# Embedding lookups, a feature-interaction layer and a three-layer tower for 2048 rows

A Trainium2 kernel in raw Bass, and a series of changes to it. Each change is traced through the code, then its result is given.

The batch of 2048 rows runs as 40 steps, eight half-chunks `n` of 256 rows with five units `g` each. Eight small tables are read by one-hot planes that the vector engine makes in `onehot` and the tensor engine multiplies in `pick_rows`; the other tables are gathered by indirect DMA into `e`. The scalar engine spreads `e` in `spread_e`, the tensor engine turns it into `win_bank`, the vector engine multiplies it with `x0` into `prod`, and `contract` sums the products in `z_bank`. Tower layers follow as jobs that `fill_t` writes to two `t_bank` banks and `empty` reads. Every engine runs its own in-order program, and counting semaphores such as `prod_made`, `hot_used`, `e_spread` and `ctx_split` order the shared buffers.

## The inputs

The reference program's inputs, by name, type and shape:

~~~text
dense_ctx: float32 [2048, 16]
ids: int32 [2048, 16]
tbl_0: float32 [12500, 16]
tbl_1: float32 [1250, 16]
tbl_2: float32 [1250, 16]
tbl_3: float32 [125000, 16]
tbl_4: float32 [1000, 16]
tbl_5: float32 [1250, 16]
tbl_6: float32 [12500, 16]
tbl_7: float32 [1000, 16]
tbl_8: float32 [12500, 16]
tbl_9: float32 [125000, 16]
tbl_10: float32 [1000, 16]
tbl_11: float32 [12500, 16]
tbl_12: float32 [1250, 16]
tbl_13: float32 [1000, 16]
tbl_14: float32 [125000, 16]
tbl_15: float32 [1000, 16]
r_x0: float32 [2048, 39, 16]
W_top1: float32 [272, 512]
b_top1: float32 [512]
W_top2: float32 [512, 256]
b_top2: float32 [256]
W_top3: float32 [256, 1]
L0_rec_w: float32 [16, 16, 16]
L0_rec_alpha: float32 [624, 16]
L0_rec_hv: float32 [16, 16, 1]
~~~

## The kernel

This version passes the check below.

~~~python
from contextlib import ExitStack
import concourse.bass as bass
from concourse import mybir
B, F, S, D, K = 2048, 39, 16, 16, 16
P = 128
HB = 256
NH = B // HB
CH = 2 * HB
NCH = B // CH
UNITS = 2 * ((F + 7) // 8)
BT = CH // P
NT = B // P
FT = (F + 7) // 8
HP = D // 2
QH = HP // 2
CW = 8
ZW = 2 * K
H1, H2 = 512, 256
VOCAB = [12500, 1250, 1250, 125000, 1000, 1250, 12500, 1000, 12500, 125000, 1000, 12500, 1250, 1000, 125000, 1000]
TP = 125
PACKS = [[5, 1, 2, 4], [7, 10, 13, 15]]
HOT = PACKS[0] + PACKS[1]
KT = {f: VOCAB[f] // TP for f in HOT}
KT_AT = {f: sum(KT[g] for g in HOT[:n]) for n, f in enumerate(HOT)}
KT_ALL = sum(KT.values())
PACK_K = [sum(KT[f] for f in pack) for pack in PACKS]
WIDEST = max(len(pack) for pack in PACKS)
SIZES = [(0, 3, 10), (3, 8, 8)]
assert all(KT[f] == size for lo, hi, size in SIZES for f in HOT[lo:hi])
SIZE_OF = {f: n for n, (lo, hi, _) in enumerate(SIZES) for f in HOT[lo:hi]}
UH = FT
FILL_OF = [0, 0, 1, 1, 2]
FILL_UNITS = [[0, 1], [2, 3], [4]]
X_TILES = 3
UNIT_TILE = [0, 0, 1, 1, 2]
LAST_UNIT = [1, 3, 4]
TILE_ROWS = [32, 32, 16]
X_ROWS = sum(TILE_ROWS)
NX = 4
NPROD = 3
NPLANE = 10
Y_TILES, QT = 4, 32
GATHERED = [[f for f in fs if f not in HOT] for fs in ([0, 1, 2, 3, 4, 5, 6], [7, 8, 9, 10, 11, 12, 13], [14, 15])]
FILL_PACK = [max([p for p, pack in enumerate(PACKS) for f in pack if f < top]) for top in (7, 14, 16)]
def _windows():
    found = []
    for ft in range(FT):
        fs = range(8 * ft, min(8 * ft + 8, F))
        found.append(next((base, inner) for base in range(S * D) for inner in range(4, 9)
                          if all(0 <= 256 * f // F - (base + 13 * (f % 8 // 2) + inner * (f % 2))
                                 and (256 * f + 255) // F - (base + 13 * (f % 8 // 2) + inner * (f % 2)) < CW
                                 for f in fs)))
    return found
WINDOWS = _windows()
def window_start(f):
    base, inner = WINDOWS[f // 8]
    return base + 13 * (f % 8 // 2) + inner * (f % 2)
EC = max(window_start(f) for f in range(8 * FT)) + CW
AT_IDENT, AT_H_MASK, AT_K_MASK, AT_ROW = 0, P, 3 * P, 3 * P + K
N_CONSTS = AT_ROW + len(SIZES)
STEPS = UH * NH
BEFORE = -1
PLANES = {BEFORE: [(0, 0, k) for k in range(max(KT[f] for f in PACKS[0]))],
          0: [(0, 1, k) for k in range(max(KT[f] for f in PACKS[1]))]}
for _c in range(1, NCH):
    for _p, _steps in [(0, range(2, 6)), (1, range(5, 9))] if _c == 1 else [(0, range(-1, 4)), (1, range(4, 8))]:
        for _k in range(max(KT[f] for f in PACKS[_p])):
            _at = 2 * UH * (_c - 1) + _steps[_k * len(_steps) // max(KT[f] for f in PACKS[_p])]
            PLANES.setdefault(_at, []).append((_c, _p, _k))
ALL_PLANES = [plane for s in sorted(PLANES) for plane in PLANES[s]]
PLANE_AT = {plane: n for n, plane in enumerate(ALL_PLANES)}
LAST_PLANE = {(c, p): max(k for (d, q, k) in ALL_PLANES if (d, q) == (c, p)) for c in range(NCH) for p in range(2)}
KEEPS = {}
for _s, _planes in sorted(PLANES.items()):
    for _c, _p, _k in _planes:
        if _k == LAST_PLANE[_c, _p] and _s != BEFORE:
            KEEPS.setdefault(_s + 2, []).append((_c, _p))
JOBS = {BEFORE: [("ids", 0, j) for j in range(len(HOT))]}
for _n in range(NH):
    for _t, _job in [(0, ("l1", _n, 0)), (1, ("l1", _n, 1)), (1, ("l1", _n, 2)), (2, ("l1", _n, 3)), (3, ("l2", _n, 0)),
                     (4, ("l2", _n, 1)), (5, ("l3", _n, 0))]:
        JOBS.setdefault(min(UH * (_n + 1) + _t, STEPS), []).append(_job)
for _s in range(STEPS):
    JOBS.get(_s, []).sort(key=lambda job: job[0] != "l3")
ALL_JOBS = [job for s in sorted(JOBS) for job in JOBS[s]]
JOB_AT = {job: n for n, job in enumerate(ALL_JOBS)}
IDS_REL = {}
for _c in range(1, NCH):
    for _j in range(len(HOT)):
        IDS_REL.setdefault(max(2 * UH * (_c - 1) - 6 + _j, 0) if _c > 1 else _j // 4, []).append((_c, _j))
CB = 8
CW1, CX = H1 // CB, B // CB
STACK_X = [0, 0, 0, 1, 1, 1, 2, 2]
def program(nc, t):
    fp32, bf16, fp16, i32 = mybir.dt.float32, mybir.dt.bfloat16, mybir.dt.float16, mybir.dt.int32
    ALU, ACT = mybir.AluOpType, mybir.ActivationFunctionType
    AX = mybir.AxisListType
    ctx = ExitStack()
    with ctx:
        def sb(name, shape, dt):
            return ctx.enter_context(nc.sbuf_tensor(name, shape, dt))
        def sem(name):
            return ctx.enter_context(nc.semaphore(name))
        banks = [ctx.enter_context(nc.psum_tensor(f"bank{n}", [P, 512], fp32)) for n in range(8)]
        win_bank, o_bank, z_bank, t_bank = banks[0:3], banks[3:5], banks[5], banks[6:8]
        consts = sb("consts", [P, N_CONSTS], fp32)
        ident = consts[:, AT_IDENT:AT_IDENT + P]
        h8_mask = consts[:, AT_H_MASK:AT_H_MASK + 2]
        h4_mask = sb("h4_mask", [P, 2], fp32)
        k_mask = consts[:, AT_K_MASK:AT_K_MASK + K]
        alpha = sb("alpha", [P, FT, K], fp32)
        row_of = sb("row_of", [P, len(SIZES)], fp32)
        id8 = sb("id8", [len(HOT), len(HOT)], fp32)
        alpha_r = sb("alpha_r", [P, 2, FT, K], fp32)
        alpha_p = sb("alpha_p", [P, FT, 3, K], bf16)
        w_hv = sb("w_hv", [P, 2, D + 1], fp32)
        v_dk = sb("v_dk", [P, 2, D], fp32)
        v_diag = sb("v_diag", [P, 2, 2 * P], fp32)
        m_w = sb("m_w", [P, UH, 2 * P], fp32)
        table = sb("table", [TP, KT_ALL, D], fp32)
        parts = sb("parts", [TP, KT_ALL, 3, D], bf16)
        ids_all = sb("ids_all", [P, NT, S], i32)
        ids_half = sb("ids_half", [len(HOT), B], fp16)
        pick = sb("pick", [len(HOT), len(HOT)], fp16)
        ids_b = sb("ids_b", [P, 2, len(HOT), CH], fp16)
        onehot = sb("onehot", [TP, NPLANE, WIDEST, CH], bf16)
        e = sb("e", [P, NT, EC], fp32)
        e_cols = sb("e_cols", [P, 2, 2, UH * P], fp32)
        x0 = sb("x0", [P, NX, HP * HB], fp32)
        warm = sb("warm", [P, 2], fp32)
        prod = sb("prod", [P, NPROD, HP * HB], fp32)
        spare = prod[:].rearrange("p a c -> p (a c)")
        n_win = FT * D // 2 * P // 2
        windows_c = spare[:, 0:n_win].bitcast(bf16).rearrange("p (g d c) -> p g d c", g=FT, d=D // 2)
        ab = spare[:, n_win:n_win + FT * P].rearrange("p (g c) -> p g c", g=FT)
        ab_t = spare[:, n_win + FT * P:n_win + 3 * FT * P].rearrange("p (s m) -> p s m", s=2)
        at_rest = n_win + 3 * FT * P
        rest = [spare[0:TP, at_rest + n * max(PACK_K) * D:at_rest + (n + 1) * max(PACK_K) * D].rearrange("p (k d) -> p k d", d=D)
                for n in range(2)]
        assert at_rest + 2 * max(PACK_K) * D <= NPROD * HP * HB
        tower = sb("tower", [P, 10 * HB], fp32)
        h1 = tower[:, 0:4 * HB].rearrange("p (a c) -> p a c", a=H1 // P)
        h2 = tower[:, 4 * HB:6 * HB].rearrange("p (a c) -> p a c", a=H2 // P)
        z_t = tower[:, 6 * HB:10 * HB].rearrange("p (n a c) -> p n a c", n=2, a=2)
        ids_hot = tower[0:len(HOT), 0:B].bitcast(i32)
        w1_ctx = sb("w1_ctx", [P, CW1 + CX], fp32)
        w1_ctx_rest = sb("w1_ctx_rest", [P, 2, CW1 + CX], fp32)
        w1_ctx_p = sb("w1_ctx_p", [P, 3, CW1 + CX], bf16)
        ctx_stack = sb("ctx_stack", [P, B], bf16)
        w1_stack = sb("w1_stack", [P, H1], bf16)
        ctx_low = sb("ctx_low", [D, B], bf16)
        w1_low = sb("w1_low", [D, H1], bf16)
        w1_z = sb("w1_z", [P, 2, H1], fp32)
        w2 = sb("w2", [P, H1 // P, H2], fp32)
        b_w3 = sb("b_w3", [P, (H1 + 2 * H2) // P], fp32)
        b1, b2, w3 = b_w3[:, 0:H1 // P], b_w3[:, H1 // P:(H1 + H2) // P], b_w3[:, (H1 + H2) // P:]
        w3_col = sb("w3_col", [P, H2 // P, QT], fp32)
        y_rows = sb("y_rows", [P, 2, HB // Y_TILES], fp32)
        in_ids = sem("in_ids")
        in_ids_0 = sem("in_ids_0")
        in_ids_hot = sem("in_ids_hot")
        in_row = sem("in_row")
        in_id8 = sem("in_id8")
        ids_stored = sem("ids_stored")
        in_ids_b = [sem(f"in_ids_b_{n}") for n in range(1, NCH)]
        ids_rel = sem("ids_rel")
        w3_cleared = sem("w3_cleared")
        w3_set = sem("w3_set")
        pick_made = sem("pick_made")
        in_h4 = sem("in_h4")
        in_consts = sem("in_consts")
        in_w_hv = sem("in_w_hv")
        in_alpha = sem("in_alpha")
        in_win = sem("in_win")
        in_table = [sem(f"in_table_{p}") for p in range(2)]
        in_tower = sem("in_tower")
        in_b_w3 = sem("in_b_w3")
        in_ctx = sem("in_ctx")
        in_x0 = [sem(f"in_x0_{slot}") for slot in range(NX)]
        gathered = [[sem(f"gathered_{n}_{j}") for j in range(3)] for n in range(NH)]
        ctx_split = sem("ctx_split")
        ctx_rest = sem("ctx_rest")
        ctx_stored = sem("ctx_stored")
        y_stored = [sem(f"y_stored_{n}") for n in range(2)]
        warm_set = sem("warm_set")
        ids_cast = sem("ids_cast")
        padded = sem("padded")
        v_made = sem("v_made")
        v_spread = sem("v_spread")
        alpha_split = sem("alpha_split")
        alpha_rest = sem("alpha_rest")
        table_split = sem("table_split")
        table_rest = sem("table_rest")
        ab_summed = sem("ab_summed")
        ab_kept = sem("ab_kept")
        ab_turned = sem("ab_turned")
        ab_t_kept = sem("ab_t_kept")
        m_summed = sem("m_summed")
        m_kept = sem("m_kept")
        hot_made = sem("hot_made")
        hot_used = sem("hot_used")
        rows_kept = sem("rows_kept")
        e_spread = sem("e_spread")
        win_turned = sem("win_turned")
        prod_made = sem("prod_made")
        z_summed = sem("z_summed")
        z_kept = sem("z_kept")
        t_filled = sem("t_filled")
        t_emptied = sem("t_emptied")
        N_TOWER_LOADS = 2 + 3 + 2 + 2
        block = ctx.enter_context(nc.Block())
        ab_bank, m_bank = [*win_bank, z_bank, z_bank], [win_bank[2], z_bank, win_bank[1]]
        ab_at, ab_t_at, in_bank = [0, 0, 0, 0, P], [P, P, P, 2 * P, 3 * P], [1, 2, 3, 5, 5]
        def fill_at(n, j):
            return 3 * n + j
        def pack_at(c, p):
            return 2 * c + p
        @block.sync
        def _(sp):
            def load_x0(tile):
                n, j = divmod(tile, X_TILES)
                row = n * X_ROWS + sum(TILE_ROWS[:j])
                if tile >= NX:
                    was_n, was_j = divmod(tile - NX, X_TILES)
                    sp.wait_ge(prod_made, was_n * UH + LAST_UNIT[was_j] + 1)
                sp.dma_start(x0[:, tile % NX, :], t["x0"][row:row + TILE_ROWS[j], :].unsqueeze(1).to_broadcast(
                    [TILE_ROWS[j], P // TILE_ROWS[j], HP * HB])).then_inc(in_x0[tile % NX], 16)
            def load_table(p):
                for f in PACKS[p]:
                    sp.dma_start(table[:, KT_AT[f]:KT_AT[f] + KT[f], :].rearrange("r k d -> r (k d)"),
                                 t[f"tbl_{f}"].rearrange("(r k) d -> r (k d)", r=TP)).then_inc(in_table[p], 16)
            ids = t["ids"].rearrange("(t p) f -> p t f", p=P)
            sp.dma_start(ids_all[:, 0:2, :], ids[:, 0:2, :]).then_inc(in_ids_0, 16)
            sp.dma_start(alpha[:], t["alpha"].rearrange("(g p) k -> p g k", p=P)).then_inc(in_alpha, 16)
            sp.dma_start(windows_c, t["windows_c"].bitcast(bf16)).then_inc(in_win, 16)
            load_table(0)
            sp.dma_start(ids_all[:, 2:, :], ids[:, 2:, :]).then_inc(in_ids, 16)
            for tile in range(2):
                load_x0(tile)
            load_table(1)
            for tile in range(2, NX):
                load_x0(tile)
            sp.wait_ge(ids_cast, 2)
            sp.dma_start(t["ids_half"][0:len(HOT), :], ids_half[:]).then_inc(ids_stored, 16)
            sp.dma_start(w1_ctx[:], t["w1_ctx"]).then_inc(in_ctx, 16)
            sp.dma_start(w1_z[:], t["w1_z"].rearrange("(a p) n -> p a n", p=P)).then_inc(in_tower, 16)
            sp.dma_start(b_w3[:], t["b_w3"]).then_inc(in_b_w3, 16)
            sp.dma_start(w2[:], t["w2"].rearrange("(a p) n -> p a n", p=P)).then_inc(in_tower, 16)
            def load_ids(c):
                if c > 1:
                    sp.wait_ge(hot_made, PLANE_AT[c - 2, 1, LAST_PLANE[c - 2, 1]] + 1)
                sp.dma_start(ids_b[:, c % 2, :, :], t["ids_half"][0:len(HOT), c * CH:(c + 1) * CH].unsqueeze(0).to_broadcast(
                    [P, len(HOT), CH])).then_inc(in_ids_b[c - 1], 16)
            def store_ctx_parts():
                sp.wait_ge(ctx_split, 3)
                for part in range(3):
                    sp.dma_start(t["w1_ctx_parts"][part].rearrange("r a c -> (r a) c"), w1_ctx_p[:, part, :]).then_inc(ctx_stored, 16)
            def load_ctx_stacks():
                sp.wait_ge(ctx_stored, 16 * 3)
                for part in range(3):
                    at = [n for n in range(8) if STACK_X[n] == part]
                    rows = t["w1_ctx_parts"][part]
                    sp.dma_start(ctx_stack[at[0] * D:(at[-1] + 1) * D, :].rearrange("p (a c) -> p a c", a=CB),
                                 rows[:, :, CW1:].unsqueeze(0).to_broadcast([len(at), D, CB, CX])).then_inc(in_tower, 16)
                rows = t["w1_ctx_parts"].rearrange("s r a c -> (s r) a c")[:, :, 0:CW1]
                sp.dma_start(w1_stack[0:6 * D, :].rearrange("p (a c) -> p a c", a=CB),
                             rows.unsqueeze(0).to_broadcast([2, 3 * D, CB, CW1])).then_inc(in_tower, 16)
                sp.dma_start(w1_stack[6 * D:, :].rearrange("p (a c) -> p a c", a=CB), rows[0:2 * D]).then_inc(in_tower, 16)
                low = t["w1_ctx_parts"][2]
                sp.dma_start(ctx_low[:].rearrange("p (a c) -> p a c", a=CB), low[:, :, CW1:]).then_inc(in_tower, 16)
                sp.dma_start(w1_low[:].rearrange("p (a c) -> p a c", a=CB), low[:, :, 0:CW1]).then_inc(in_tower, 16)
            def store_y(n):
                sp.wait_ge(t_emptied, JOB_AT["l3", n, 0] + 1)
                sp.dma_start(t["out"][n].rearrange("(q b) -> q b", q=Y_TILES), y_rows[0:P:QT, n % 2, :]).then_inc(y_stored[n % 2], 16)
            sp.wait_ge(ids_stored, 16)
            load_ids(1)
            for tile in range(NX, X_TILES * NH):
                load_x0(tile)
                if tile == NX:
                    store_ctx_parts()
                elif tile == NX + 1:
                    load_ctx_stacks()
                elif tile == NX + 2:
                    load_ids(2)
                elif tile == 10:
                    load_ids(3)
                if tile >= 4 * X_TILES and tile % X_TILES == 0:
                    store_y(tile // X_TILES - 4)
            for n in range(NH - 4, NH):
                store_y(n)
            for n in range(2):
                sp.wait_ge(y_stored[n], 16 * NH // 2)
        @block.gpsimd
        def _(pool):
            pool.wait_ge(in_ids_0, 16)
            for n in range(NH):
                if n == 1:
                    pool.wait_ge(in_ids, 16)
                for j in range(3):
                    for f in GATHERED[j]:
                        for tile in range(2 * n, 2 * n + 2):
                            nc.gpsimd.indirect_dma_start(
                                out=e[:, tile, f * D:(f + 1) * D], out_offset=None, in_=t[f"tbl_{f}"][:, :],
                                in_offset=bass.IndirectOffsetOnAxis(ap=ids_all[:, tile, f:f + 1], axis=0)
                            ).then_inc(gathered[n][j], 16)
        @block.vector
        def _(dve):
            def make_plane(c, p, k):
                pack, at = PACKS[p], len(PACKS[0]) * p
                hi = sum(KT[f] > k for f in pack)
                if k == 0 and c == 0:
                    dve.wait_ge(t_emptied, JOB_AT["ids", c, at + len(pack) - 1] + 1)
                elif k == 0:
                    dve.wait_ge(ids_rel, (c - 1) * len(HOT) + at + len(pack))
                n = PLANE_AT[c, p, k]
                if n >= NPLANE:
                    dve.wait_ge(hot_used, n - NPLANE + 1)
                nc.vector.tensor_scalar(onehot[:, n % NPLANE, 0:hi, :], ids_b[0:TP, c % 2, at:at + hi, :],
                                        float(k), None, ALU.is_equal).then_inc(hot_made, 1)
            def keep_rows(c, p):
                dve.wait_ge(hot_used, PLANE_AT[c, p, LAST_PLANE[c, p]] + 1)
                for i, f in enumerate(PACKS[p]):
                    src = o_bank[i // 2][:, i % 2 * BT * 3 * D:(i % 2 + 1) * BT * 3 * D].rearrange("p (b s d) -> p b d s", b=BT, s=3)
                    made = nc.vector.tensor_reduce(e[:, c * BT:(c + 1) * BT, f * D:(f + 1) * D], src, AX.X, ALU.add)
                made.then_inc(rows_kept, 1)
            def split_off(p, n):
                ks = slice(0, PACK_K[0]) if p == 0 else slice(PACK_K[0], KT_ALL)
                src = table[:, ks, :] if n == 0 else rest[0][:, 0:PACK_K[p], :]
                dve.wait_ge(table_split, 3 * p + n + 1)
                nc.vector.tensor_tensor(rest[n][:, 0:PACK_K[p], :], src, parts[:, ks, n, :], ALU.subtract).then_inc(table_rest, 1)
            nc.vector.memset(warm[:], 0.0).then_inc(warm_set, 1)
            nc.vector.memset(e[:, :, S * D:], 0.0).then_inc(padded, 1)
            nc.vector.memset(w3_col[:], 0.0).then_inc(w3_cleared, 1)
            dve.wait_ge(in_id8, 16)
            nc.vector.tensor_copy(pick[:], id8[:]).then_inc(pick_made, 1)
            dve.wait_ge(in_ids_hot, 16)
            nc.vector.tensor_scalar(ids_half[:, 0:CH], ids_hot[:, 0:CH], 2048.0, None, ALU.min).then_inc(ids_cast, 1)
            dve.wait_ge(in_alpha, 16)
            for n in range(3):
                src = alpha[:] if n == 0 else alpha_r[:, n - 1, :, :]
                if n > 0:
                    dve.wait_ge(alpha_rest, n)
                nc.vector.tensor_copy(alpha_p[:, :, n, :], src).then_inc(alpha_split, 1)
                if n < 2:
                    dve.wait_ge(alpha_split, n + 1)
                    nc.vector.tensor_tensor(alpha_r[:, n, :, :], src, alpha_p[:, :, n, :], ALU.subtract).then_inc(alpha_rest, 1)
            nc.vector.tensor_scalar(ids_half[:, CH:], ids_hot[:, CH:], 2048.0, None, ALU.min).then_inc(ids_cast, 1)
            for n, plane in enumerate(PLANES[BEFORE]):
                make_plane(*plane)
                if n == 0:
                    split_off(0, 0)
                elif n == 2:
                    split_off(0, 1)
                elif n == 3:
                    dve.wait_ge(in_consts, 16)
                    dve.wait_ge(v_made, 1)
                    for a in range(2):
                        made = nc.vector.tensor_tensor(
                            v_diag[:, a, :].rearrange("p (g k h) -> p g k h", g=HP, k=K),
                            v_dk[:, a, :].rearrange("p (g h) -> p g h", g=HP).unsqueeze(2).to_broadcast([P, HP, K, 2]),
                            k_mask.unsqueeze(1).unsqueeze(3).to_broadcast([P, HP, K, 2]), ALU.mult)
                    made.then_inc(v_spread, 1)
            split_off(1, 0)
            keep_rows(0, 0)
            split_off(1, 1)
            def multiply(s):
                n, g = divmod(s, UH)
                tile = n * X_TILES + UNIT_TILE[g]
                j = FILL_OF[g]
                dve.wait_ge(in_x0[tile % NX], 16 * (tile // NX + 1))
                dve.wait_ge(win_turned, fill_at(n, j) + 1)
                if s >= NPROD:
                    dve.wait_ge(z_summed, s - NPROD + 1)
                at = FILL_UNITS[j].index(g) * HB
                nc.vector.tensor_tensor(
                    prod[:, s % NPROD, :].rearrange("p (q b) -> p q b", q=HP), x0[:, tile % NX, :].rearrange("p (q b) -> p q b", q=HP),
                    win_bank[j][:, at:at + HB].unsqueeze(1).to_broadcast([P, HP, HB]), ALU.mult).then_inc(prod_made, 1)
            def split_ctx(n):
                dve.wait_ge(ctx_split, n + 1)
                if n == 1:
                    dve.wait_ge(ctx_rest, 1)
                nc.vector.tensor_tensor(w1_ctx_rest[:, n, :], w1_ctx[:] if n == 0 else w1_ctx_rest[:, 0, :],
                                        w1_ctx_p[:, n, :], ALU.subtract).then_inc(ctx_rest, 1)
            for s in range(STEPS):
                for pack in KEEPS.get(s, []):
                    keep_rows(*pack)
                multiply(s)
                for plane in PLANES.get(s, []):
                    make_plane(*plane)
                if s in (2, 3):
                    split_ctx(s - 2)
                elif s == 4:
                    dve.wait_ge(in_b_w3, 16)
                    dve.wait_ge(w3_cleared, 1)
                    nc.vector.tensor_copy(w3_col[:, :, 0:1], w3.unsqueeze(2)).then_inc(w3_set, 1)
        @block.scalar
        def _(act):
            def empty(job):
                kind, n, m = job
                src = t_bank[JOB_AT[job] % 2]
                act.wait_ge(t_filled, JOB_AT[job] + 1)
                if kind == "ids":
                    row = SIZE_OF[HOT[m]]
                    made = nc.scalar.activation(ids_b[0:TP, n % 2, m, :], src[0:TP, :], ACT.Identity, bias=row_of[0:TP, row:row + 1])
                elif kind == "l1":
                    made = nc.scalar.activation(h1[:, m, :], src[:, 0:HB], ACT.Relu, bias=b1[:, m:m + 1])
                elif kind == "l2":
                    made = nc.scalar.activation(h2[:, m, :], src[:, 0:HB], ACT.Relu, bias=b2[:, m:m + 1])
                else:
                    if n >= 2:
                        act.wait_ge(y_stored[n % 2], 16 * (n // 2))
                    made = nc.scalar.copy(y_rows[:, n % 2, :], src[:, 0:HB // Y_TILES])
                made.then_inc(t_emptied, 1)
            def spread_e(n, j):
                act.wait_ge(rows_kept, pack_at(n // 2, FILL_PACK[j]) + 1)
                for i in range(j + 1):
                    act.wait_ge(gathered[n][i], 16 * 2 * len(GATHERED[i]))
                if n >= 2:
                    act.wait_ge(win_turned, fill_at(n - 2, j) + 1)
                if n == 0 and j == 2:
                    act.wait_ge(padded, 1)
                for ft in range(2 * j, min(2 * j + 2, FT)):
                    base, inner = WINDOWS[ft]
                    for lo in range(2):
                        src = bass.AP(e, 2 * n * EC + base + inner * lo, [[NT * EC, P], [EC, 2], [13, 4], [0, 2], [1, CW]])
                        dst = bass.AP(e_cols, n % 2 * 2 * UH * P + ft * P + 2 * CW * lo,
                                      [[4 * UH * P, P], [UH * P, 2], [4 * CW, 4], [CW, 2], [1, CW]])
                        made = nc.scalar.copy(dst, src)
                made.then_inc(e_spread, 1)
            def take_row_off(c, j):
                if j == 0:
                    act.wait_ge(in_ids_b[c - 1], 16)
                ids = ids_b[0:TP, c % 2, j, :]
                row = SIZE_OF[HOT[j]]
                nc.scalar.activation(ids, ids, ACT.Identity, bias=row_of[0:TP, row:row + 1]).then_inc(ids_rel, 1)
            def keep_part(p, n):
                if n == 0:
                    act.wait_ge(in_table[p], 16 * len(PACKS[p]))
                else:
                    act.wait_ge(table_rest, 2 * p + n)
                ks = slice(0, PACK_K[0]) if p == 0 else slice(PACK_K[0], KT_ALL)
                nc.scalar.copy(parts[:, ks, n, :], table[:, ks, :] if n == 0 else rest[n - 1][:, 0:PACK_K[p], :]).then_inc(table_split, 1)
            def split_ctx(n):
                if n == 0:
                    act.wait_ge(in_ctx, 16)
                else:
                    act.wait_ge(ctx_rest, n)
                nc.scalar.copy(w1_ctx_p[:, n, :], w1_ctx[:] if n == 0 else w1_ctx_rest[:, n - 1, :]).then_inc(ctx_split, 1)
            def keep_z(n):
                act.wait_ge(z_summed, UH * (n + 1))
                nc.scalar.copy(z_t[:, n % 2, :, :].rearrange("p a c -> p (a c)"), z_bank[:]).then_inc(z_kept, 1)
            def cut_m(units, bank, mask):
                act.wait_ge(m_summed, units[-1] // 2 + 1)
                for h in range(2):
                    made = nc.scalar.activation(
                        m_w[:, units[0]:units[-1] + 1, :].rearrange("p u (a h) -> p (u a) h", h=2)[:, :, h],
                        bank[:, 0:len(units) * 2 * P].rearrange("p (a h) -> p a h", h=2)[:, :, h], ACT.Copy, scale=mask[:, h:h + 1])
                made.then_inc(m_kept, 1)
            act.dma_start(ids_hot, t["ids_t"][0:len(HOT), :]).then_inc(in_ids_hot, 16)
            act.dma_start(id8[:], t["consts"][0:len(HOT), 0:len(HOT)]).then_inc(in_id8, 16)
            act.dma_start(row_of[:], t["consts"][:, AT_ROW:AT_ROW + len(SIZES)]).then_inc(in_row, 16)
            act.dma_start(w_hv[:], t["w_hv"].rearrange("(a p) h -> p a h", p=P)).then_inc(in_w_hv, 16)
            act.wait_ge(warm_set, 1)
            nc.scalar.activation(warm[:, 1:2], warm[:, 0:1], ACT.Identity)
            act.dma_start(consts[:], t["consts"]).then_inc(in_consts, 16)
            act.dma_start(h4_mask[:], t["consts"][0:P:2, AT_H_MASK:AT_H_MASK + 2].unsqueeze(0).to_broadcast([2, P // 2, 2])).then_inc(in_h4, 16)
            act.wait_ge(in_row, 16)
            for job in JOBS[BEFORE][:len(PACKS[0])]:
                empty(job)
            keep_part(0, 0)
            act.wait_ge(in_w_hv, 16)
            for a in range(2):
                made = nc.scalar.activation(v_dk[:, a, :], w_hv[:, a, 0:D], ACT.Copy, scale=w_hv[:, a, D:D + 1])
            made.then_inc(v_made, 1)
            for job in JOBS[BEFORE][len(PACKS[0]):]:
                empty(job)
            keep_part(0, 1)
            for ft in range(FT):
                act.wait_ge(ab_summed, in_bank[ft])
                nc.scalar.copy(ab[:, ft, :], ab_bank[ft][:, ab_at[ft]:ab_at[ft] + P]).then_inc(ab_kept, 1)
                if ft == 1:
                    keep_part(0, 2)
            for ft in range(FT):
                act.wait_ge(ab_turned, in_bank[ft])
                src = ab_bank[ft][:, ab_t_at[ft]:ab_t_at[ft] + P].rearrange("p (s m c) -> p s m c", s=2, c=CW)
                for a in range(2):
                    made = nc.scalar.copy(ab_t[:, :, ft * P:(ft + 1) * P].rearrange("p s (m h c) -> p s m h c", h=2, c=CW)[:, a],
                                          src[:, a].unsqueeze(2).to_broadcast([P, 8, 2, CW]))
                made.then_inc(ab_t_kept, 1)
            keep_part(1, 0)
            act.wait_ge(in_consts, 16)
            act.wait_ge(in_h4, 16)
            cut_m([0, 1], m_bank[0], h4_mask[:])
            cut_m([2, 3], m_bank[1], h4_mask[:])
            keep_part(1, 1)
            cut_m([4], m_bank[2], h8_mask)
            spread_e(0, 0)
            keep_part(1, 2)
            for s in range(STEPS):
                n, g = divmod(s, UH)
                if s == 0:
                    split_ctx(0)
                if g == 0 and n > 0:
                    keep_z(n - 1)
                if g in (0, 2):
                    spread_e(n, FILL_OF[g + 2])
                elif g == 3 and n + 1 < NH:
                    spread_e(n + 1, 0)
                if s in (1, 2):
                    split_ctx(s)
                if s == UH:
                    act.wait_ge(in_b_w3, 16)
                for job in JOBS.get(s, []):
                    empty(job)
                for field in IDS_REL.get(s, []):
                    take_row_off(*field)
            keep_z(NH - 1)
            for job in JOBS[STEPS]:
                empty(job)
        @block.tensor
        def _(pe):
            def fill_t(job):
                kind, n, m = job
                at = JOB_AT[job]
                out = t_bank[at % 2]
                if at >= 2:
                    pe.wait_ge(t_emptied, at - 1)
                if kind == "ids":
                    pe.wait_ge(ids_cast, 1)
                    made = nc.tensor.matmul(out[0:TP, :], pick[:, m:m + 1].to_broadcast([len(HOT), TP]), ids_half[:, 0:CH], start=True, stop=True)
                elif kind == "l1":
                    x = slice(n * HB, (n + 1) * HB)
                    w = slice(m * P, (m + 1) * P)
                    nc.tensor.matmul(out[:, 0:HB], w1_stack[:, w], ctx_stack[:, x], start=True, stop=False)
                    nc.tensor.matmul(out[:, 0:HB], w1_low[:, w], ctx_low[:, x], start=False, stop=False)
                    if m == 0:
                        pe.wait_ge(z_kept, n + 1)
                    nc.tensor.matmul(out[:, 0:HB], w1_z[:, 0, w], z_t[:, n % 2, 0, :], start=False, stop=False)
                    made = nc.tensor.matmul(out[:, 0:HB], w1_z[:, 1, w], z_t[:, n % 2, 1, :], start=False, stop=True)
                elif kind == "l2":
                    for k in range(H1 // P):
                        if m == 0:
                            pe.wait_ge(t_emptied, JOB_AT["l1", n, k] + 1)
                        made = nc.tensor.matmul(out[:, 0:HB], w2[:, k, m * P:(m + 1) * P], h1[:, k, :], start=k == 0, stop=k == H1 // P - 1)
                else:
                    yw = HB // Y_TILES
                    if n == 0:
                        pe.wait_ge(w3_set, 1)
                    for k in range(H2 // P):
                        pe.wait_ge(t_emptied, JOB_AT["l2", n, k] + 1)
                        for q in range(Y_TILES):
                            made = nc.tensor.matmul(out[q * QT:(q + 1) * QT, 0:yw], w3_col[:, k, :], h2[:, k, q * yw:(q + 1) * yw],
                                                    start=k == 0, stop=k == H2 // P - 1)
                made.then_inc(t_filled, 1)
            def pick_rows(c, p, k):
                pe.wait_ge(hot_made, PLANE_AT[c, p, k] + 1)
                if k == 0 and (c, p) != (0, 0):
                    pe.wait_ge(rows_kept, pack_at(c, p))
                for i, f in enumerate(PACKS[p]):
                    if k >= KT[f]:
                        continue
                    for bt in range(BT):
                        at = (i % 2 * BT + bt) * 3 * D
                        made = nc.tensor.matmul(o_bank[i // 2][:, at:at + 3 * D],
                                                onehot[:, PLANE_AT[c, p, k] % NPLANE, i, bt * P:(bt + 1) * P],
                                                parts[:, KT_AT[f] + k, :, :].rearrange("p s d -> p (s d)"),
                                                start=k == 0 and i % 2 == 0 and bt == 0, stop=k == KT[f] - 1, skip_group_check=True)
                made.then_inc(hot_used, 1)
            def turn_windows(n, j):
                pe.wait_ge(e_spread, fill_at(n, j) + 1)
                if n > 0:
                    pe.wait_ge(prod_made, UH * (n - 1) + FILL_UNITS[j][-1] + 1)
                for i, g in enumerate(FILL_UNITS[j]):
                    for bt in range(2):
                        if j < 2:
                            src = e_cols[:, n % 2, bt, 2 * j * P + i:(2 * j + 2) * P:2]
                        else:
                            src = e_cols[:, n % 2, bt, 4 * P:]
                        made = nc.tensor.transpose(win_bank[j][:, i * HB + bt * P:i * HB + (bt + 1) * P], src, ident)
                made.then_inc(win_turned, 1)
            def contract(s):
                n, g = divmod(s, UH)
                if g == 0 and n > 0:
                    pe.wait_ge(z_kept, n)
                pe.wait_ge(prod_made, s + 1)
                for hp in range(HP):
                    a, q = divmod(hp, QH)
                    made = nc.tensor.matmul(z_bank[q * ZW:(q + 1) * ZW, a * HB:(a + 1) * HB], m_w[:, g, hp * ZW:(hp + 1) * ZW],
                                            prod[:, s % NPROD, hp * HB:(hp + 1) * HB], start=g == 0 and a == 0, stop=g == UH - 1,
                                            skip_group_check=True)
                made.then_inc(z_summed, 1)
            def sum_ab(ft):
                for d in range(D // 2):
                    at = ab_at[ft] + d * K
                    for n in range(3):
                        made = nc.tensor.matmul(ab_bank[ft][:, at:at + K], windows_c[:, ft, d, :], alpha_p[:, ft, n, :],
                                                start=n == 0, stop=n == 2)
                made.then_inc(ab_summed, 1)
            def turn_ab(ft):
                pe.wait_ge(ab_kept, in_bank[ft])
                nc.tensor.transpose(ab_bank[ft][:, ab_t_at[ft]:ab_t_at[ft] + P], ab[:, ft, :], ident).then_inc(ab_turned, 1)
            def sum_m(units, bank):
                for i, g in enumerate(units):
                    for a in range(2):
                        if g < 4:
                            w = ab_t[:, a, g // 2 * 2 * P + g % 2:(g // 2 + 1) * 2 * P:2]
                        else:
                            w = ab_t[:, a, 4 * P:]
                        made = nc.tensor.matmul(bank[:, i * 2 * P:(i + 1) * 2 * P], w, v_diag[:, a, :], start=a == 0, stop=a == 1)
                made.then_inc(m_summed, 1)
            pe.wait_ge(pick_made, 1)
            for job in JOBS[BEFORE]:
                fill_t(job)
            pe.wait_ge(in_win, 16)
            pe.wait_ge(alpha_split, 3)
            for ft in range(FT):
                sum_ab(ft)
            pe.wait_ge(in_consts, 16)
            turn_ab(0)
            turn_ab(1)
            pe.wait_ge(table_split, 3)
            for n, plane in enumerate(PLANES[BEFORE]):
                pick_rows(*plane)
                if n in (1, 2, 3):
                    turn_ab(n + 1)
                elif n == 5:
                    pe.wait_ge(v_spread, 1)
                    pe.wait_ge(ab_t_kept, 5)
                    sum_m([0, 1], m_bank[0])
                elif n == 6:
                    sum_m([2, 3], m_bank[1])
                elif n == 7:
                    sum_m([4], m_bank[2])
            turn_windows(0, 0)
            pe.wait_ge(table_split, 6)
            pe.wait_ge(m_kept, 3)
            for s in range(STEPS):
                n, g = divmod(s, UH)
                if g in (1, 3):
                    turn_windows(n, FILL_OF[g + 1])
                elif g == 4 and n + 1 < NH:
                    turn_windows(n + 1, 0)
                if s > 0:
                    contract(s - 1)
                for plane in PLANES[0] if s == 0 else PLANES.get(s - 1, []) if s > 1 else []:
                    pick_rows(*plane)
                if s == UH:
                    pe.wait_ge(in_tower, 16 * N_TOWER_LOADS)
                for job in JOBS.get(s, []):
                    fill_t(job)
            contract(STEPS - 1)
            for job in JOBS[STEPS]:
                fill_t(job)
def _constants():
    import numpy as np
    part = np.arange(P)
    windows_c = np.zeros((P, FT, D // 2, 2, 8, CW), np.uint16)
    for f in range(F):
        for g in range(256):
            j, d = divmod(g, D)
            windows_c[(f % 8) * 16 + j, f // 8, d // 2, d % 2, f % 8, (256 * f + g) // F - window_start(f)] = 0x3F80
    h_mask = ((part[:, None] // CW) % 2 == np.arange(2 * P)[None, :] % 2).astype(np.float32)
    k_mask = (part[:, None] % K == np.arange(K)[None, :]).astype(np.float32)
    first_row = -part[:, None] * np.array([size for _, _, size in SIZES], np.float32)
    return {"windows_c": windows_c.reshape(P, FT, D // 2, P),
            "consts": np.concatenate([np.eye(P, dtype=np.float32), h_mask, k_mask, first_row], axis=1, dtype=np.float32)}
def kernel(**inputs):
    import numpy as np
    import concourse.bacc as bacc
    from concourse.bass_utils import run_bass_kernel_spmd
    a = {name: np.asarray(value) for name, value in inputs.items()}
    w1 = a["W_top1"]
    x0 = np.concatenate([a["r_x0"], np.zeros((B, 8 * FT - F, D), np.float32)], axis=1)
    x0 = x0.reshape(2 * NCH, HB, FT, 8, HP, 2).transpose(0, 2, 3, 5, 4, 1)
    arrays = _constants()
    arrays.update({f"tbl_{f}": a[f"tbl_{f}"] for f in range(S)})
    arrays.update({
        "ids": a["ids"], "ids_t": a["ids"].T[HOT + [f for f in range(S) if f not in HOT]],
        "x0": x0.reshape(NCH * UNITS * 2 * CW, HP * HB),
        "alpha": np.concatenate([a["L0_rec_alpha"], np.zeros((P * FT - S * F, K), np.float32)]),
        "w_hv": np.concatenate([a["L0_rec_w"].transpose(2, 0, 1), a["L0_rec_hv"].transpose(1, 0, 2)], axis=2)
                .reshape(D // 2, 2, K, D + 1).transpose(1, 0, 2, 3).reshape(D * K, D + 1),
        "w1_z": w1[0:K * D].reshape(K, HP, 2, H1).transpose(1, 0, 2, 3).reshape(K * D, H1),
        "w1_ctx": np.concatenate([w1[K * D:].reshape(P, CW1), a["dense_ctx"].T.reshape(P, CX)], axis=1), "w2": a["W_top2"],
        "b_w3": np.concatenate([a["b_top1"].reshape(H1 // P, P), a["b_top2"].reshape(H2 // P, P),
                                a["W_top3"].reshape(H2 // P, P)]).T,
    })
    arrays = {f"{name}_dram": np.ascontiguousarray(value) for name, value in arrays.items()}
    nc = bacc.Bacc("TRN2", target_bir_lowering=False, num_devices=1)
    t = {name.removesuffix("_dram"): nc.dram_tensor(name, value.shape, mybir.dt.from_np(value.dtype), kind="ExternalInput").ap()
         for name, value in arrays.items()}
    t["ids_half"] = nc.dram_tensor("ids_half_dram", (S, B), mybir.dt.float16).ap()
    t["w1_ctx_parts"] = nc.dram_tensor("w1_ctx_parts_dram", (3, D, CB, CW1 + CX), mybir.dt.bfloat16).ap()
    out = nc.dram_tensor("out_dram", (B, 1), mybir.dt.float32, kind="ExternalOutput").ap()
    t["out"] = out.rearrange("(c b) o -> c (b o)", c=2 * NCH)
    program(nc, t)
    return run_bass_kernel_spmd(nc, [arrays], core_ids=[0]).results[0]["out_dram"]
~~~

## The check

Each version is built for the chip and then run in the instruction-level simulator with its race detector on. The run must end, and the outputs must be finite and agree with the reference within bounds. A version can fail by a data race (a PSUM bank conflict among them), a semaphore race, a deadlock, NaN or inf, wrong values, a read of memory that it has not written, or a refusal by the build. The simulator fills memory that was never written with NaN and refuses most reads of bytes that still belong to an earlier tile.

## Change 1, to the kernel above

~~~diff
--- before.py
+++ after.py
@@ -280,9 +280,9 @@
                     store_ctx_parts()
                 elif tile == NX + 1:
                     load_ctx_stacks()
-                elif tile == NX + 2:
+                elif tile == 2 * X_TILES + 2:
                     load_ids(2)
-                elif tile == 10:
+                elif tile == 4 * X_TILES + 2:
                     load_ids(3)
                 if tile >= 4 * X_TILES and tile % X_TILES == 0:
                     store_y(tile // X_TILES - 4)
~~~

The change issues `load_ids(2)` after `load_x0(8)` and `load_ids(3)` after `load_x0(14)`, with `NX` left at 4. Two things are to be checked: whether the `prod_made` count that `load_x0(8)` waits for is reached while the scalar engine waits in `take_row_off(2, 0)`, and whether `load_ids(3)` overwrites its half of `ids_b` only after the last plane that reads it.

With `NX` at 4, `load_x0(8)` reuses the slot of tile 4 and waits for `prod_made` at 5 + 3 + 1 = 9. `load_ids(2)` follows it on the sync queue, and `take_row_off(2, 0)` in scalar step 4 waits for that load. `keep_z(0)` stands in scalar step 5, behind it. In tensor step 5, `fill_t` of `("l1", 0, 0)` waits for `z_kept` at 1, so tensor step 6, which picks planes 26 to 29, does not start. The vector engine finishes `multiply(6)`, giving 7, and in step 7 `keep_rows(1, 0)` waits for `hot_used` at 28, the pick of plane 27.

So scalar waits for sync, sync at 7 of 9 for vector, vector at 26 of 28 for tensor, and tensor for scalar's `keep_z(0)`.

`load_ids(3)` waits for `hot_made` at 36, one past the last plane of chunk 1, so that overwrite is ordered. `load_x0(14)` asks for 19 where 17 are possible during `take_row_off(3, 0)`, a second circle, but tile 8 comes first on the queue.

Verdict: it deadlocks.

Result: the version deadlocked.

~~~text
DeadlockException: Deadlock detected!
simulate(): machine quiescent with 19 timeline(s) still parked — deadlock:
  Core 0: ACT waits for SP, SP waits for DVE, DVE waits for PE, PE waits for ACT.
  Core 0: ACT is stuck at I-1037 (Activation, kernel.py:435): in_ids_b_2 (Sem107) is 0 and must be >= 16. SP I-99 (DMACopy, kernel.py:252) would add 16, but comes 1 instruction after I-97, where SP is stuck.
  Core 0: SP is stuck at I-97 (DMACopy, kernel.py:226): prod_made (Sem176) is 7 and must be >= 9. DVE I-679 (TensorTensor, kernel.py:375) would a
~~~

## Change 2, to the kernel above

This one passes the check and is taken as given; some later changes start from it.

~~~diff
--- before.py
+++ after.py
@@ -36,9 +36,9 @@
 LAST_UNIT = [1, 3, 4]
 TILE_ROWS = [32, 32, 16]
 X_ROWS = sum(TILE_ROWS)
-NX = 4
+NX = 5
 NPROD = 3
-NPLANE = 10
+NPLANE = 8
 Y_TILES, QT = 4, 32
 GATHERED = [[f for f in fs if f not in HOT] for fs in ([0, 1, 2, 3, 4, 5, 6], [7, 8, 9, 10, 11, 12, 13], [14, 15])]
 FILL_PACK = [max([p for p, pack in enumerate(PACKS) for f in pack if f < top]) for top in (7, 14, 16)]
@@ -280,9 +280,9 @@
                     store_ctx_parts()
                 elif tile == NX + 1:
                     load_ctx_stacks()
-                elif tile == NX + 2:
+                elif tile == 2 * X_TILES + 2:
                     load_ids(2)
-                elif tile == 10:
+                elif tile == 4 * X_TILES + 2:
                     load_ids(3)
                 if tile >= 4 * X_TILES and tile % X_TILES == 0:
                     store_y(tile // X_TILES - 4)
@@ -498,22 +498,24 @@
             keep_part(1, 2)
             for s in range(STEPS):
                 n, g = divmod(s, UH)
-                if s == 0:
-                    split_ctx(0)
                 if g == 0 and n > 0:
                     keep_z(n - 1)
                 if g in (0, 2):
                     spread_e(n, FILL_OF[g + 2])
                 elif g == 3 and n + 1 < NH:
                     spread_e(n + 1, 0)
-                if s in (1, 2):
-                    split_ctx(s)
                 if s == UH:
-                    act.wait_ge(in_b_w3, 16)
+                    act.wait_ge(in_tower, 16 * N_TOWER_LOADS)
                 for job in JOBS.get(s, []):
                     empty(job)
                 for field in IDS_REL.get(s, []):
                     take_row_off(*field)
+                if s in (0, 1, 2):
+                    if s == 0:
+                        act.wait_ge(in_ctx, 16)
+                    else:
+                        act.wait_ge(ctx_rest, s)
+                    nc.scalar.copy(w1_ctx_p[:, s, :], w1_ctx[:] if s == 0 else w1_ctx_rest[:, s - 1, :]).then_inc(ctx_split, 1)
             keep_z(NH - 1)
             for job in JOBS[STEPS]:
                 empty(job)
~~~

## Change 3, on top of change 2

This one passes the check and is taken as given; some later changes start from it.

~~~diff
--- before.py
+++ after.py
@@ -498,6 +498,8 @@
             keep_part(1, 2)
             for s in range(STEPS):
                 n, g = divmod(s, UH)
+                if s < 3:
+                    split_ctx(s)
                 if g == 0 and n > 0:
                     keep_z(n - 1)
                 if g in (0, 2):
@@ -505,17 +507,11 @@
                 elif g == 3 and n + 1 < NH:
                     spread_e(n + 1, 0)
                 if s == UH:
-                    act.wait_ge(in_tower, 16 * N_TOWER_LOADS)
+                    act.wait_ge(in_b_w3, 16)
                 for job in JOBS.get(s, []):
                     empty(job)
                 for field in IDS_REL.get(s, []):
                     take_row_off(*field)
-                if s in (0, 1, 2):
-                    if s == 0:
-                        act.wait_ge(in_ctx, 16)
-                    else:
-                        act.wait_ge(ctx_rest, s)
-                    nc.scalar.copy(w1_ctx_p[:, s, :], w1_ctx[:] if s == 0 else w1_ctx_rest[:, s - 1, :]).then_inc(ctx_split, 1)
             keep_z(NH - 1)
             for job in JOBS[STEPS]:
                 empty(job)
~~~

## Change 4, to the kernel above

~~~diff
--- before.py
+++ after.py
@@ -36,9 +36,9 @@
 LAST_UNIT = [1, 3, 4]
 TILE_ROWS = [32, 32, 16]
 X_ROWS = sum(TILE_ROWS)
-NX = 4
+NX = 5
 NPROD = 3
-NPLANE = 10
+NPLANE = 8
 Y_TILES, QT = 4, 32
 GATHERED = [[f for f in fs if f not in HOT] for fs in ([0, 1, 2, 3, 4, 5, 6], [7, 8, 9, 10, 11, 12, 13], [14, 15])]
 FILL_PACK = [max([p for p, pack in enumerate(PACKS) for f in pack if f < top]) for top in (7, 14, 16)]
@@ -77,8 +77,8 @@
             KEEPS.setdefault(_s + 2, []).append((_c, _p))
 JOBS = {BEFORE: [("ids", 0, j) for j in range(len(HOT))]}
 for _n in range(NH):
-    for _t, _job in [(0, ("l1", _n, 0)), (1, ("l1", _n, 1)), (1, ("l1", _n, 2)), (2, ("l1", _n, 3)), (3, ("l2", _n, 0)),
-                     (4, ("l2", _n, 1)), (5, ("l3", _n, 0))]:
+    for _t, _job in [(0, ("l1", _n, 0)), (0, ("l1", _n, 1)), (1, ("l1", _n, 2)), (1, ("l1", _n, 3)), (2, ("l2", _n, 0)),
+                     (3, ("l2", _n, 1)), (4, ("l3", _n, 0))]:
         JOBS.setdefault(min(UH * (_n + 1) + _t, STEPS), []).append(_job)
 for _s in range(STEPS):
     JOBS.get(_s, []).sort(key=lambda job: job[0] != "l3")
~~~

The change sets `NX` to 5 and `NPLANE` to 8, and schedules most of the tower jobs in `JOBS` one step earlier. Two things are to be checked: whether planes 8 and 9, made before the step loop, get their `hot_used` counts without needing later vector work, and whether each tower job finds its `t_bank` emptied and its `h1` or `h2` input written.

With `NPLANE` 8, planes 8 and 9 wait for `hot_used` at 1 and 2. The tensor engine picks planes 0 and 1 after `pe.wait_ge(table_split, 3)`. The third count is `keep_part(0, 2)`, which needs `ab_summed` at 2 and `table_rest` at 2. `alpha_split` at 3 lets `sum_ab` run and comes before any plane; `split_off(0, 0)` and `split_off(0, 1)` follow planes 0 and 2. All the vector work needed stands before plane 8, and `turn_ab(2)` comes only after the pick of plane 1.

`fill_t` of job `at` waits for `t_emptied` at `at - 1`, so the job two earlier, on the same bank, is empty. Both engines take the same `JOBS` list. Jobs 8 to 11 are `l1` in steps 5 and 6, and job 12, `("l2", 0, 0)` in step 7, waits for `t_emptied` at 12, so all of `h1` is written. `l3` waits for both `l2` jobs in the same way. Rewriting `h1` waits for a later `t_filled`; by the Trainium skill (TensorE: Matmul & The Clock Gate) matmuls complete in program order, so the old reads are done.

Verdict: it passes the check.

Result: the version passed the check.

## Change 5, to the kernel above

~~~diff
--- before.py
+++ after.py
@@ -36,9 +36,9 @@
 LAST_UNIT = [1, 3, 4]
 TILE_ROWS = [32, 32, 16]
 X_ROWS = sum(TILE_ROWS)
-NX = 4
+NX = 5
 NPROD = 3
-NPLANE = 10
+NPLANE = 8
 Y_TILES, QT = 4, 32
 GATHERED = [[f for f in fs if f not in HOT] for fs in ([0, 1, 2, 3, 4, 5, 6], [7, 8, 9, 10, 11, 12, 13], [14, 15])]
 FILL_PACK = [max([p for p, pack in enumerate(PACKS) for f in pack if f < top]) for top in (7, 14, 16)]
@@ -335,6 +335,7 @@
             nc.vector.tensor_copy(pick[:], id8[:]).then_inc(pick_made, 1)
             dve.wait_ge(in_ids_hot, 16)
             nc.vector.tensor_scalar(ids_half[:, 0:CH], ids_hot[:, 0:CH], 2048.0, None, ALU.min).then_inc(ids_cast, 1)
+            nc.vector.tensor_scalar(ids_half[:, CH:], ids_hot[:, CH:], 2048.0, None, ALU.min).then_inc(ids_cast, 1)
             dve.wait_ge(in_alpha, 16)
             for n in range(3):
                 src = alpha[:] if n == 0 else alpha_r[:, n - 1, :, :]
@@ -344,14 +345,13 @@
                 if n < 2:
                     dve.wait_ge(alpha_split, n + 1)
                     nc.vector.tensor_tensor(alpha_r[:, n, :, :], src, alpha_p[:, :, n, :], ALU.subtract).then_inc(alpha_rest, 1)
-            nc.vector.tensor_scalar(ids_half[:, CH:], ids_hot[:, CH:], 2048.0, None, ALU.min).then_inc(ids_cast, 1)
             for n, plane in enumerate(PLANES[BEFORE]):
                 make_plane(*plane)
-                if n == 0:
+                if n == 1:
                     split_off(0, 0)
-                elif n == 2:
+                elif n == 3:
                     split_off(0, 1)
-                elif n == 3:
+                elif n == 4:
                     dve.wait_ge(in_consts, 16)
                     dve.wait_ge(v_made, 1)
                     for a in range(2):
~~~

The change sets `NX` to 5 and `NPLANE` to 8, casts the rest of `ids_half` before the alpha split, and moves `split_off(0, 0)`, `split_off(0, 1)` and the `v_diag` product one plane later. Two things are to be checked: whether `table_split` reaches 3 before `make_plane` first waits on `hot_used`, and whether both `ids_cast` counts still cover the columns their waiters read.

Planes 0 to 7 carry no `hot_used` wait, and plane 8 is the first, with `hot_used` at 1. By then the vector engine has passed `split_off(0, 0)` after plane 1 and `split_off(0, 1)` after plane 3. `keep_part(0, 0)` waits for the table load, `keep_part(0, 1)` needs `table_rest` at 1, and `keep_part(0, 2)` needs `table_rest` at 2 and `ab_summed` at 2. `sum_ab` needs `alpha_split` at 3, which precedes plane 0, and the `v_diag` product needs `v_made`, which the scalar engine gives before `keep_part(0, 1)`. So `table_split` reaches 3 without plane 8, and plane 0 is then picked.

The cast of `ids_half[:, 0:CH]` still comes first and the cast of `ids_half[:, CH:]` directly after it. The Trainium skill (PSUM — Partial Sum Buffer) calls the VectorE queue strict FIFO, so count 1 belongs to the first 512 columns. `fill_t` waits for `ids_cast` at 1 and reads `ids_half[:, 0:CH]`; the sync engine waits for 2 and stores all columns. Both casts read `ids_hot` behind the wait on `in_ids_hot`, so each count covers its reader.

Verdict: it passes the check.

Result: the version passed the check.

## Change 6, on top of change 3

~~~diff
--- before.py
+++ after.py
@@ -498,14 +498,14 @@
             keep_part(1, 2)
             for s in range(STEPS):
                 n, g = divmod(s, UH)
-                if s < 3:
-                    split_ctx(s)
                 if g == 0 and n > 0:
                     keep_z(n - 1)
                 if g in (0, 2):
                     spread_e(n, FILL_OF[g + 2])
                 elif g == 3 and n + 1 < NH:
                     spread_e(n + 1, 0)
+                if s in (1, 2):
+                    split_ctx(s)
                 if s == UH:
                     act.wait_ge(in_b_w3, 16)
                 for job in JOBS.get(s, []):
~~~

The change removes the `split_ctx(s)` call at the start of scalar steps 0 to 2 and adds one after `spread_e` for steps 1 and 2. Two things are to be checked: whether all three parts of `w1_ctx_p` are written before `store_ctx_parts` reads them, and whether `ctx_split` receives the first count that the vector engine's `split_ctx(0)` waits for.

`store_ctx_parts` starts with `sp.wait_ge(ctx_split, 3)`. The scalar engine's `split_ctx` adds one to that semaphore per call, and two calls are left, for parts 1 and 2. Part 0 of `w1_ctx_p` has no writer, which is a fault of its own, but two increments do not reach 3, so the store that reads part 0 is never issued.

In vector step 2, `split_ctx(0)` runs `dve.wait_ge(ctx_split, n + 1)` with n = 0 and so wants the first count. Its own increment, the first of `ctx_rest`, stands behind that wait. On the scalar side, step 0 holds `spread_e(0, 1)` and `take_row_off`, and step 1 opens with `split_ctx(1)`, since `g` is 1 and no `spread_e` falls there. That call waits for `ctx_rest` at 1 before its copy and its increment of `ctx_split`.

The vector engine holds 0 of 1 on `ctx_split` and the scalar engine 0 of 1 on `ctx_rest`; each count stands behind the other wait. `spread_e(0, 2)` in scalar step 2 is cut off too, so the tensor engine stops in `turn_windows(0, 2)` with `e_spread` at 2 of 3.

Verdict: it deadlocks.

Result: the version deadlocked.

~~~text
DeadlockException: Deadlock detected!
simulate(): machine quiescent with 46 timeline(s) still parked — deadlock:
  core 0 I-1015: parked on SemWait { wait: SyncWait { sync_type: semaphore, id: 153, ant_name: Some("ctx_rest"), wait_mode: sem_ge_imm, wait_value: Some(1), wait_reg: None }, receive_overhead_ns: 8 }
  core 0 I-1016: parked on DeviceAcquire { device: Engine { engine: Activation, component: WAIT_STAGE }, role: OTHER, parts: DeviceParts { mask: 65535, mode: 0 } }
  core 0 I-1017: parked on DeviceAcquire { device: Engine { engine: Activation, component: WAIT_STAGE }, role: OTHER, parts: DeviceParts { mask: 65535, mode: 0 } }
  core 0 I-1018: parked on DeviceAcquire { device: Engine { engine: Activation, component: WAIT_STAGE }, role: OTHER, parts: DeviceParts { mask: 65535, mode: 0 } }
[cut]
~~~

## Change 7, on top of change 3

~~~diff
--- before.py
+++ after.py
@@ -498,14 +498,16 @@
             keep_part(1, 2)
             for s in range(STEPS):
                 n, g = divmod(s, UH)
-                if s < 3:
-                    split_ctx(s)
+                if s == 0:
+                    split_ctx(0)
                 if g == 0 and n > 0:
                     keep_z(n - 1)
                 if g in (0, 2):
                     spread_e(n, FILL_OF[g + 2])
                 elif g == 3 and n + 1 < NH:
                     spread_e(n + 1, 0)
+                if s in (1, 2):
+                    split_ctx(s)
                 if s == UH:
                     act.wait_ge(in_b_w3, 16)
                 for job in JOBS.get(s, []):
~~~

The change keeps the scalar engine's `split_ctx(0)` at the start of step 0 and moves `split_ctx(1)` and `split_ctx(2)` behind `spread_e` in their steps. Two things are to be checked: whether each `ctx_rest` count those calls wait for can arrive in the new order, and whether `ctx_split` reaches 3 only once all of `w1_ctx_p` is written.

`split_ctx(1)` in scalar step 1 waits for `ctx_rest` at 1, given by the vector engine at the end of its step 2. That step needs `win_turned` at 2 from `spread_e(0, 1)`, `ids_rel` at 4 from four `take_row_off` calls, and `ctx_split` at 1, all of scalar step 0. Planes 18 to 20 ask for `hot_used` up to 13, and tensor step 0 leaves it at 18.

`split_ctx(2)` waits for `ctx_rest` at 2, given at the end of vector step 3. `multiply(3)` again needs `win_turned` at 2, planes 21 and 22 ask for 14 and 15, and `ctx_split` at 2 comes from scalar step 1. `spread_e(0, 2)`, now ahead of it, waits for `rows_kept` at 2, the gathers and `padded`; `keep_rows(0, 1)` opens vector step 2. None of these waits on `split_ctx(2)`, so both counts arrive.

The scalar calls are `split_ctx(0)`, `split_ctx(1)` and `split_ctx(2)`, one each and in that order. Each writes `w1_ctx_p[:, n, :]` with its own n and adds one. Three increments stand for three written parts, so `sp.wait_ge(ctx_split, 3)` covers the whole store.

Verdict: it passes the check.

Result: the version passed the check.

## Change 8, on top of change 4

~~~diff
--- before.py
+++ after.py
@@ -77,8 +77,8 @@
             KEEPS.setdefault(_s + 2, []).append((_c, _p))
 JOBS = {BEFORE: [("ids", 0, j) for j in range(len(HOT))]}
 for _n in range(NH):
-    for _t, _job in [(0, ("l1", _n, 0)), (0, ("l1", _n, 1)), (1, ("l1", _n, 2)), (1, ("l1", _n, 3)), (2, ("l2", _n, 0)),
-                     (3, ("l2", _n, 1)), (4, ("l3", _n, 0))]:
+    for _t, _job in [(0, ("l1", _n, 0)), (1, ("l1", _n, 1)), (1, ("l1", _n, 2)), (2, ("l1", _n, 3)), (3, ("l2", _n, 0)),
+                     (4, ("l2", _n, 1)), (5, ("l3", _n, 0))]:
         JOBS.setdefault(min(UH * (_n + 1) + _t, STEPS), []).append(_job)
 for _s in range(STEPS):
     JOBS.get(_s, []).sort(key=lambda job: job[0] != "l3")
~~~

The change returns the tower jobs in `JOBS` to the later steps, with `NX` at 5 and `NPLANE` at 8. Two things are to be checked: whether `fill_t` and `empty` still take the jobs in one order, with each `t_bank` emptied before its refill, and whether `y_rows` is rewritten only after the `y_stored` count of its previous store can arrive.

`JOB_AT` numbers the jobs from the same `JOBS` lists over which both `fill_t` and `empty` loop, so one order serves both engines. In step 10 the sort puts `("l3", 0, 0)`, job 14, before `("l1", 1, 0)`, job 15. `fill_t` waits for `t_emptied` at `at - 1`, which is job `at - 2` on the same bank, and `empty` waits for `t_filled` at `at + 1`. Job 10 in step 6 needs job 8, emptied in scalar step 5; job 14 needs both `l2` jobs, the second emptied in scalar step 9. No fill needs an `empty` of a later step.

`empty` of `("l3", n, 0)` with n ≥ 2 waits for `y_stored[n % 2]` at `16 * (n // 2)`, so `store_y(n - 2)` must have landed. Stores 0 to 3 follow tiles 12, 15, 18 and 21, whose `load_x0` asks for `prod_made` at 14, 19, 24 and 29; the waiting jobs stand in scalar steps 20, 25, 30 and 35. Jobs for n = 6 and 7 come after the loop and need `store_y(4)` and `store_y(5)`, whose rows are emptied in steps 30 and 35. Every rewrite waits for a store that can finish.

Verdict: it passes the check.

Result: the version passed the check.

## Change 9, on top of change 3

~~~diff
--- before.py
+++ after.py
@@ -63,10 +63,10 @@
 PLANES = {BEFORE: [(0, 0, k) for k in range(max(KT[f] for f in PACKS[0]))],
           0: [(0, 1, k) for k in range(max(KT[f] for f in PACKS[1]))]}
 for _c in range(1, NCH):
-    for _p, _steps in [(0, range(2, 6)), (1, range(5, 9))] if _c == 1 else [(0, range(-1, 4)), (1, range(4, 8))]:
+    for _p, _steps in [(0, range(-1, 5)), (1, range(4, 8))]:
         for _k in range(max(KT[f] for f in PACKS[_p])):
             _at = 2 * UH * (_c - 1) + _steps[_k * len(_steps) // max(KT[f] for f in PACKS[_p])]
-            PLANES.setdefault(_at, []).append((_c, _p, _k))
+            PLANES.setdefault(max(_at, 2), []).append((_c, _p, _k))
 ALL_PLANES = [plane for s in sorted(PLANES) for plane in PLANES[s]]
 PLANE_AT = {plane: n for n, plane in enumerate(ALL_PLANES)}
 LAST_PLANE = {(c, p): max(k for (d, q, k) in ALL_PLANES if (d, q) == (c, p)) for c in range(NCH) for p in range(2)}
@@ -506,6 +506,8 @@
                     spread_e(n, FILL_OF[g + 2])
                 elif g == 3 and n + 1 < NH:
                     spread_e(n + 1, 0)
+                if s in (1, 2):
+                    split_ctx(s)
                 if s == UH:
                     act.wait_ge(in_b_w3, 16)
                 for job in JOBS.get(s, []):
~~~

The change reschedules the one-hot planes, with seven of them at step 2, and adds a `split_ctx(s)` call after `spread_e` in scalar steps 1 and 2. Two things are to be checked: whether `ctx_split` reaching 3 means that all parts of `w1_ctx_p` are final, and whether `make_plane` at step 3 gets its `hot_used` counts while the scalar engine waits in `split_ctx(2)`.

The scalar engine now calls `split_ctx(0)` in step 0, `split_ctx(1)` twice in step 1, and `split_ctx(2)` twice in step 2. Each call adds one to `ctx_split`, so the counts 1, 2 and 3 belong to parts 0, 1 and 1. The second `split_ctx(1)` asks for `ctx_rest` at 1, which has already come. `sp.wait_ge(ctx_split, 3)` therefore passes on a count given in scalar step 1, and `store_ctx_parts` sends all three parts, with `w1_ctx_p[:, 2, :]` not yet written.

Plane 26 in vector step 3 asks for `hot_used` at 26 - 8 + 1 = 19, the pick of plane 18 in tensor step 3. That pick stands behind `turn_windows(0, 2)`, which needs `spread_e(0, 2)`; the first `split_ctx(2)` stands ahead of that call and waits for `ctx_rest` at 2, which the vector engine gives only after plane 26. This is a second fault, a closed circle, and it also keeps part 2 from ever being written.

The sync engine does not belong to that circle. `load_x0(5)` needs `prod_made` at 2 only, so the store goes ahead and reads unwritten bytes of `w1_ctx_p`.

Verdict: it reads memory that it has not written, or goes out of bounds.

Result: the version read memory that it had not written, or went out of bounds.

~~~text
RuntimeError: Attempt to read data for sbuf tensor w1_ctx_p (id: 32) accessed memory that's uninitialized
~~~

## Change 10, on top of change 3

~~~diff
--- before.py
+++ after.py
@@ -459,22 +459,26 @@
             act.dma_start(ids_hot, t["ids_t"][0:len(HOT), :]).then_inc(in_ids_hot, 16)
             act.dma_start(id8[:], t["consts"][0:len(HOT), 0:len(HOT)]).then_inc(in_id8, 16)
             act.dma_start(row_of[:], t["consts"][:, AT_ROW:AT_ROW + len(SIZES)]).then_inc(in_row, 16)
-            act.dma_start(w_hv[:], t["w_hv"].rearrange("(a p) h -> p a h", p=P)).then_inc(in_w_hv, 16)
+            act.dma_start(windows_c, t["windows_c"].bitcast(bf16)).then_inc(in_win, 16)
             act.wait_ge(warm_set, 1)
             nc.scalar.activation(warm[:, 1:2], warm[:, 0:1], ACT.Identity)
+            act.dma_start(w_hv[:], t["w_hv"].rearrange("(a p) h -> p a h", p=P)).then_inc(in_w_hv, 16)
             act.dma_start(consts[:], t["consts"]).then_inc(in_consts, 16)
             act.dma_start(h4_mask[:], t["consts"][0:P:2, AT_H_MASK:AT_H_MASK + 2].unsqueeze(0).to_broadcast([2, P // 2, 2])).then_inc(in_h4, 16)
             act.wait_ge(in_row, 16)
             for job in JOBS[BEFORE][:len(PACKS[0])]:
                 empty(job)
             keep_part(0, 0)
+            for job in JOBS[BEFORE][len(PACKS[0]):len(PACKS[0]) + 2]:
+                empty(job)
+            keep_part(0, 1)
+            for job in JOBS[BEFORE][len(PACKS[0]) + 2:]:
+                empty(job)
             act.wait_ge(in_w_hv, 16)
             for a in range(2):
                 made = nc.scalar.activation(v_dk[:, a, :], w_hv[:, a, 0:D], ACT.Copy, scale=w_hv[:, a, D:D + 1])
             made.then_inc(v_made, 1)
-            for job in JOBS[BEFORE][len(PACKS[0]):]:
-                empty(job)
-            keep_part(0, 1)
+            keep_part(0, 2)
             for ft in range(FT):
                 act.wait_ge(ab_summed, in_bank[ft])
                 nc.scalar.copy(ab[:, ft, :], ab_bank[ft][:, ab_at[ft]:ab_at[ft] + P]).then_inc(ab_kept, 1)
@@ -498,14 +502,16 @@
             keep_part(1, 2)
             for s in range(STEPS):
                 n, g = divmod(s, UH)
-                if s < 3:
-                    split_ctx(s)
+                if s == 0:
+                    split_ctx(0)
                 if g == 0 and n > 0:
                     keep_z(n - 1)
                 if g in (0, 2):
                     spread_e(n, FILL_OF[g + 2])
                 elif g == 3 and n + 1 < NH:
                     spread_e(n + 1, 0)
+                if s in (1, 2):
+                    split_ctx(s)
                 if s == UH:
                     act.wait_ge(in_b_w3, 16)
                 for job in JOBS.get(s, []):
~~~

The change adds a load of `windows_c` on the scalar queue, reorders the scalar setup, adds a `keep_part(0, 2)` call before the `ab` copies, and moves `split_ctx(1)` and `split_ctx(2)` behind `spread_e`. Two things are to be checked: whether `in_win` at 16 means that `windows_c` is final, and whether each `table_split` count stands for the part its waiter reads.

The sync engine already loads `windows_c` with `then_inc(in_win, 16)`, and the scalar engine now issues the same load with the same increment. Both write the same columns of `prod`, from two queues, and the scalar program holds no wait ahead of its copy. `pe.wait_ge(in_win, 16)` asks for half of the 32. The Trainium skill (DMA: Bandwidth & Descriptors) says that nothing orders DMAs across the engines but a waited completion semaphore, and that two DMAs in flight on one semaphore can fill its count together before either has landed. At 16 the windows need not be complete, and a late write can land in `prod` after `multiply(0)` has put its product there. The two writes of `prod` race.

`keep_part(0, 2)` runs before the `ab` loop and again at `ft == 1`, giving counts 3 and 4. `split_off(1, 0)` waits for `table_split` at 4 and so can read parts of pack 1 before `keep_part(1, 0)` writes them. This second fault comes later: its count needs `ab_summed` at 2, behind the tensor engine's `in_win` wait, while the doubled load is issued ahead of the scalar engine's first wait.

Verdict: it fails with a data race.

Result: the version failed with a data race.

~~~text
RaceCondition: Single-core race (core 0)
WRITE(prod) without proper synchronization with prior op WRITE(prod) that updates in_win to 16, but this WRITE only waited on in_win >= 0. Both are SDMA packets (numbered per (queue, engine) ring, over the whole run, in the order their producers registered them): prior is packets on HWDGE queue of SP (qSPDynamicHW) engines 0,1,2,3,4,5,6,7,8,9,10,11,12,13,14,15 (#2 on engine 0); current is packets on HWDGE queue of Activation (qActDynamicHW) engines 0,1,2,3,4,5,6,7,8,9,10,11,12,13,14,15 (#3 on engine 0): different DMA queues, and nothing but a waited semaphore orders packets across queues. Reme [cut]
[cut]
~~~

## Change 11, on top of change 2

~~~diff
--- before.py
+++ after.py
@@ -498,14 +498,18 @@
             keep_part(1, 2)
             for s in range(STEPS):
                 n, g = divmod(s, UH)
+                if s == 0:
+                    split_ctx(0)
                 if g == 0 and n > 0:
                     keep_z(n - 1)
                 if g in (0, 2):
                     spread_e(n, FILL_OF[g + 2])
                 elif g == 3 and n + 1 < NH:
                     spread_e(n + 1, 0)
+                if s in (1, 2):
+                    split_ctx(s)
                 if s == UH:
-                    act.wait_ge(in_tower, 16 * N_TOWER_LOADS)
+                    act.wait_ge(in_b_w3, 16)
                 for job in JOBS.get(s, []):
                     empty(job)
                 for field in IDS_REL.get(s, []):
@@ -593,9 +597,9 @@
                 made.then_inc(z_summed, 1)
             def sum_ab(ft):
                 for d in range(D // 2):
-                    at = ab_at[ft] + d * K
+                    at = ft % 4 * P + d * K
                     for n in range(3):
-                        made = nc.tensor.matmul(ab_bank[ft][:, at:at + K], windows_c[:, ft, d, :], alpha_p[:, ft, n, :],
+                        made = nc.tensor.matmul(ab_bank[ft // 4][:, at:at + K], windows_c[:, ft, d, :], alpha_p[:, ft, n, :],
                                                 start=n == 0, stop=n == 2)
                 made.then_inc(ab_summed, 1)
             def turn_ab(ft):
~~~

The change adds `split_ctx` calls in scalar steps 0 to 2, waits on `in_b_w3` at step `UH`, and has `sum_ab` write to `ab_bank[ft // 4]` at column `ft % 4 * P`. Two things are to be checked: whether `ctx_split` at 3 means that `w1_ctx_p` is final, and whether the copies into `ab` read the columns that `sum_ab` writes.

In the version it starts from, the inlined copy ends each of scalar steps 0 to 2 with one increment of `ctx_split`. With the added calls, `split_ctx(0)` and the inlined copy of step 0 give counts 1 and 2, both for part 0, and `split_ctx(1)` gives 3. `sp.wait_ge(ctx_split, 3)` passes while `w1_ctx_p[:, 2, :]` is unwritten, so 3 does not mean final. This fault lies inside the step loop.

`sum_ab` now writes groups 0 to 3 to `ab_bank[0]` at columns 0, 128, 256 and 384, and group 4 to `ab_bank[1]` at 0. The scalar copies still read `ab_bank[ft][:, ab_at[ft]:ab_at[ft] + P]`. For `ft` 1 that is columns 0 to 127 of `ab_bank[1]`, the tensor `bank1`, released by `ab_summed` at `in_bank[1]` = 2. At that count groups 0 and 1 are summed, both in `bank0`; the one `sum_ab` call that writes `bank1` is the fifth.

The copy reads unwritten PSUM. For `ft` 2 the copy reads `win_bank[2]`, where `sum_ab` writes nothing at all. These copies precede `for s in range(STEPS):`, so they are met before the context fault.

Verdict: it reads memory that it has not written, or goes out of bounds.

Result: the version read memory that it had not written, or went out of bounds.

~~~text
RuntimeError: Attempt to read data for psum tensor bank1 (id: 2) accessed memory that's uninitialized
~~~
